# A change to a kernel

A Trainium2 kernel in Tile for eight cores. Each change is traced through the code before it is run; then its result is given, and at the end why.

## The inputs

From the reference program:

~~~python
kernel_name = 'mk_sandwich_d1_jaxref_r8_e04fa8'
_drawn_inputs = setup_float32
def setup_float32(seed: int=0):
    np.random.seed(seed)
    _w = jnp.asarray
    def _L0_attn_setup():
        import jax, jax.numpy as jnp
        import numpy as np
        DIM = 256
        HIDDEN = 256
        HEADS = 4
        HD = HIDDEN // HEADS
        EPS = 1e-06
        BATCH = 4
        SEQ = 256
        key = jax.random.key(0)
        k0, k1, k2, k3 = jax.random.split(key, 4)
        s = 0.02
        x = jax.random.normal(k0, (BATCH, SEQ, DIM), dtype=jnp.float32)
        W_in = jax.random.normal(k1, (HIDDEN, DIM), dtype=jnp.float32) * s
        W_gate = jax.random.normal(k2, (4 * HIDDEN, HIDDEN), dtype=jnp.float32) * s
        b_gate = jnp.zeros((4 * HIDDEN,), dtype=jnp.float32)
        rms_w = jnp.ones((HD,), dtype=jnp.float32)
        W_out = jax.random.normal(k3, (DIM, HIDDEN), dtype=jnp.float32) * s
        return {'x': x, 'W_in': W_in, 'W_gate': W_gate, 'b_gate': b_gate, 'rms_w': rms_w, 'W_out': W_out}
    _L0_attn_in = _L0_attn_setup()
    def _L0_ffn_setup():
        import jax, jax.numpy as jnp
        import numpy as np
        ALPHA = 1.702
        LIMIT = 7.0
        TOP_K = 4
        B, S, H = (1, 128, 256)
        E, D = (16, 256)
        key = jax.random.key(0)
        ks = jax.random.split(key, 7)
        s = 0.02
        return {'hidden_states': jax.random.normal(ks[0], (B, S, H), dtype=jnp.float32), 'router_weight': jax.random.normal(ks[1], (E, H), dtype=jnp.float32) * s, 'router_bias': jax.random.normal(ks[2], (E,), dtype=jnp.float32) * s, 'gate_up_proj': jax.random.normal(ks[3], (E, H, 2 * D), dtype=jnp.float32) * s, 'gate_up_proj_bias': jax.random.normal(ks[4], (E, 2 * D), dtype=jnp.float32) * s, 'down_proj': jax.random.normal(ks[5], (E, D, H), dtype=jnp.float32) * s, 'down_proj_bias': jax.random.normal(ks[6], (E, H), dtype=jnp.float32) * s}
    _L0_ffn_in = _L0_ffn_setup()
    _d = {'L0_attn_x': _L0_attn_in['x'], 'L0_attn_W_in': _L0_attn_in['W_in'], 'L0_attn_W_gate': _L0_attn_in['W_gate'], 'L0_attn_b_gate': _L0_attn_in['b_gate'], 'L0_attn_rms_w': _L0_attn_in['rms_w'], 'L0_attn_W_out': _L0_attn_in['W_out'], 'L0_ffn_router_weight': _L0_ffn_in['router_weight'], 'L0_ffn_router_bias': _L0_ffn_in['router_bias'], 'L0_ffn_gate_up_proj': _L0_ffn_in['gate_up_proj'], 'L0_ffn_gate_up_proj_bias': _L0_ffn_in['gate_up_proj_bias'], 'L0_ffn_down_proj': _L0_ffn_in['down_proj'], 'L0_ffn_down_proj_bias': _L0_ffn_in['down_proj_bias']}
    _x0 = _d['L0_attn_x']
    _d['L0_attn_x'] = jax.random.normal(jax.random.fold_in(jax.random.key(0), 1), (16, 256, 256), dtype=_x0.dtype)
    del _x0
    return _d
def setup_float32(seed=0):
    import zlib
    import numpy as np
    out = dict(_drawn_inputs(seed))
    spreads = {'L0_attn_b_gate': (0.0, 0.1), 'L0_attn_rms_w': (1.0, 0.2)}
    factors = {}
    for name, (base, spread) in spreads.items():
        noise = np.random.default_rng([zlib.crc32(name.encode()), seed]).standard_normal(out[name].shape)
        drawn = base * np.exp(spread * noise) if base else spread * noise
        out[name] = jnp.asarray(drawn.astype(out[name].dtype))
    for name, factor in factors.items():
        out[name] = (out[name] * factor).astype(out[name].dtype)
    return out
def setup_inputs():
    return {k: jnp.asarray(v).astype(jnp.bfloat16) for k, v in setup_float32(0).items()}
~~~

## The kernel

This version passes the check below.

~~~python
from concourse import mybir, bass
from concourse.masks import make_identity
dt = mybir.dt
AF = mybir.ActivationFunctionType
OP = mybir.AluOpType
AX = mybir.AxisListType.X
BF, F32, F32R = dt.bfloat16, dt.float32, dt.float32r
E = 16
C7 = 11.91392
def input_shard_spec():
    return {"L0_attn_x": (("core_a", "core_b", "hbm"), None, None)}
def kernel(tc, ins, outs):
    import math
    nc = tc.nc
    V, S, G, T, D = nc.vector, nc.scalar, nc.gpsimd, nc.tensor, nc.sync
    c7 = 11.914 / (1.0 + math.exp(-11.914))
    with (
        tc.sbuf_pool(name="const", bufs=1) as cp,
        tc.sbuf_pool(name="wts", bufs=1) as wp,
        tc.sbuf_pool(name="act", bufs=1) as ap,
        tc.tile_pool(name="dram", bufs=1, space=bass.MemoryType.DRAM) as dp,
    ):
        x_sb = cp.tile([128, 4, 256], BF, name="x_sb")
        D.dma_start(x_sb[:], ins["L0_attn_x"][:].flatten_outer_dims().rearrange("(n p) d -> p n d", p=128))
        win = cp.tile([128, 2, 256], BF, name="win")
        D.dma_start(win[:], ins["L0_attn_W_in"][:].rearrange("(k p) d -> p k d", p=128))
        wg = cp.tile([128, 4, 2, 256], BF, name="wg")
        wg_src = ins["L0_attn_W_gate"][:].rearrange("(hp two t j) h -> hp two j t h", hp=2, two=2, t=4)
        for hp in range(2):
            for two in range(2):
                D.dma_start(wg[64 * two:64 * two + 64, :, hp, :], wg_src[hp, two])
        wout = cp.tile([128, 2, 256], BF, name="wout")
        D.dma_start(wout[:], ins["L0_attn_W_out"][:].rearrange("(k p) d -> p k d", p=128))
        small = cp.tile([9, 128], BF, name="small")
        bg_src = ins["L0_attn_b_gate"][:].rearrange("(hp two t j) -> hp t two j", hp=2, two=2, t=4)
        for hp in range(2):
            G.dma_start(small[4 * hp:4 * hp + 4, :].rearrange("t (two j) -> t two j", two=2), bg_src[hp])
        rms = ins["L0_attn_rms_w"][:].rearrange("(o j) -> o j", o=1)
        G.dma_start(small[8:9, 0:64], rms)
        G.dma_start(small[8:9, 64:128], rms)
        gub = cp.tile([16, 512], BF, name="gub")
        G.dma_start(gub[:], ins["L0_ffn_gate_up_proj_bias"][:])
        db = cp.tile([16, 256], BF, name="db")
        G.dma_start(db[:], ins["L0_ffn_down_proj_bias"][:])
        wr = cp.tile([16, 256], BF, name="wr")
        G.dma_start(wr[:], ins["L0_ffn_router_weight"][:])
        br = cp.tile([1, 16], BF, name="br")
        G.dma_start(br[:], ins["L0_ffn_router_bias"][:].rearrange("(o e) -> o e", o=1))
        wgu, wd = [], []
        gu_src = ins["L0_ffn_gate_up_proj"][:].rearrange("e (k p) n -> e p k n", p=128)
        d_src = ins["L0_ffn_down_proj"][:].rearrange("e (k p) n -> e p k n", p=128)
        for e in range(E):
            a = wp.tile([128, 2, 512], BF, name=f"wgu{e}")
            D.dma_start(a[:], gu_src[e])
            b = wp.tile([128, 2, 256], BF, name=f"wd{e}")
            D.dma_start(b[:], d_src[e])
            wgu.append(a)
            wd.append(b)
        idf = cp.tile([128, 128], F32, name="idf")
        make_identity(nc, idf[:])
        idb = cp.tile([128, 128], BF, name="idb")
        V.tensor_copy(idb[:], idf[:])
        bo32 = cp.tile([128, 128], F32, name="bo32")
        V.memset(bo32[:], 0.0)
        V.memset(bo32[0:64, 0:64], 1.0 / 64)
        V.memset(bo32[64:128, 64:128], 1.0 / 64)
        bones = cp.tile([128, 128], F32R, name="bones")
        V.tensor_copy(bones[:], bo32[:])
        on32 = cp.tile([1, 128], F32, name="on32")
        V.memset(on32[:], 1.0)
        ones = cp.tile([1, 128], F32R, name="ones")
        V.tensor_copy(ones[:], on32[:])
        eps5 = cp.tile([128, 1], F32, name="eps5")
        V.memset(eps5[:], 1e-5)
        eps6 = cp.tile([128, 1], F32, name="eps6")
        V.memset(eps6[:], 1e-6)
        brr = cp.tile([1, 16], F32R, name="brr")
        V.tensor_copy(brr[:], br[:])
        def stats(src_of, nm):
            mv = ap.tile([128, 4, 2], F32, name="mv" + nm)
            for n in range(4):
                st = ap.tile([128, 6], F32, name=f"st{nm}{n}")
                V.bn_stats(st[:], src_of(n))
                V.bn_aggr(mv[:, n, :], st[:])
            rs = ap.tile([128, 4], F32, name="rs" + nm)
            ln = ap.tile([128, 4], F32, name="ln" + nm)
            S.activation(ln[:], mv[:, :, 1], AF.Ln, bias=eps5[:])
            S.activation(rs[:], ln[:], AF.Exp, scale=-0.5)
            return mv, rs
        with tc.psum_pool(name="psA", bufs=8) as pa:
            def bank(dtype=F32, n=512):
                return pa.tile([128, n], dtype, name="bk", tag="bk")
            winT = cp.tile([128, 2, 256], F32R, name="winT")
            woutT = cp.tile([128, 2, 256], F32R, name="woutT")
            wgT = cp.tile([128, 2, 8, 128], F32R, name="wgT")
            p = bank(BF, 1024)
            for k in range(2):
                for m in range(2):
                    T.transpose(p[:, (k * 2 + m) * 128:(k * 2 + m + 1) * 128], win[:, m, k * 128:(k + 1) * 128], idb[:])
            V.tensor_copy(winT[:].rearrange("p k h -> p (k h)"), p[:, 0:512])
            mv1, rs1 = stats(lambda n: x_sb[:, n, :], "1")
            xn = ap.tile([128, 4, 256], F32, name="xn")
            for n in range(4):
                V.tensor_scalar(xn[:, n, :], x_sb[:, n, :], mv1[:, n, 0:1], rs1[:, n:n + 1], op0=OP.subtract, op1=OP.mult)
            for k in range(2):
                p = bank(BF, 1024)
                for m in range(8):
                    T.transpose(p[:, m * 128:(m + 1) * 128], wg[:, m // 2, m % 2, k * 128:(k + 1) * 128], idb[:])
                S.activation(wgT[:, k].rearrange("p m j -> p (m j)"), p[:], AF.Copy)
            xnT = ap.tile([128, 2, 512], F32R, name="xnT")
            for k in range(2):
                p = bank()
                for n in range(4):
                    T.transpose(p[:, n * 128:(n + 1) * 128], xn[:, n, k * 128:(k + 1) * 128], idf[:])
                V.tensor_copy(xnT[:, k, :], p[:])
            p = bank(BF, 1024)
            T.transpose(p[:, 0:9], small[:], idb[0:9, 0:9])
            sv = cp.tile([128, 9], F32, name="sv")
            V.tensor_copy(sv[:], p[:, 0:9])
            svh = cp.tile([128, 9], F32, name="svh")
            V.tensor_scalar(svh[:], sv[:], 0.5, None, op0=OP.mult)
            xpT = ap.tile([128, 2, 512], F32R, name="xpT")
            for m in range(2):
                p = bank()
                for k in range(2):
                    T.matmul(p[:], winT[:, k, m * 128:(m + 1) * 128], xnT[:, k, :], start=(k == 0), stop=(k == 1))
                V.tensor_copy(xpT[:, m, :], p[:])
            c_all = ap.tile([128, 2, 512], F32, name="c_all")
            to = ap.tile([128, 2, 512], F32, name="to")
            def gate(t, hp):
                p = bank()
                for k in range(2):
                    T.matmul(p[:], wgT[:, k, t * 2 + hp, :], xpT[:, k, :], start=(k == 0), stop=(k == 1))
                return p
            for hp in range(2):
                gf = ap.tile([128, 512], F32, name=f"gf{hp}")
                gi = ap.tile([128, 512], F32, name=f"gi{hp}")
                gc = ap.tile([128, 512], F32, name=f"gc{hp}")
                p = gate(1, hp)
                S.activation(gf[:], p[:], AF.Tanh, scale=0.5, bias=svh[:, hp * 4 + 1:hp * 4 + 2])
                V.tensor_scalar(gf[:], gf[:], 0.5, 0.5, op0=OP.mult, op1=OP.add)
                p = gate(0, hp)
                S.activation(gi[:], p[:], AF.Exp, bias=sv[:, hp * 4:hp * 4 + 1])
                p = gate(3, hp)
                S.activation(gc[:], p[:], AF.Tanh, bias=sv[:, hp * 4 + 3:hp * 4 + 4])
                V.tensor_tensor(gi[:], gi[:], gc[:], op=OP.mult)
                for b in range(2):
                    sl = slice(b * 256, (b + 1) * 256)
                    V.tensor_tensor_scan(c_all[:, hp, sl], gf[:, sl], gi[:, sl], 0.0, op0=OP.mult, op1=OP.add)
            for hp in range(2):
                p = gate(2, hp)
                S.activation(to[:, hp, :], p[:], AF.Tanh, scale=0.5, bias=svh[:, hp * 4 + 2:hp * 4 + 3])
            p = bank(BF, 1024)
            for k in range(2):
                for m in range(2):
                    T.transpose(p[:, (k * 2 + m) * 128:(k * 2 + m + 1) * 128], wout[:, m, k * 128:(k + 1) * 128], idb[:])
            V.tensor_scalar(woutT[:].rearrange("p k h -> p (k h)"), p[:, 0:512], 0.5, None, op0=OP.mult)
            rr = ap.tile([128, 2, 512], F32, name="rr")
            for hp in range(2):
                c2 = ap.tile([128, 512], F32R, name=f"c2{hp}")
                V.tensor_tensor(c2[:], c_all[:, hp, :], c_all[:, hp, :], op=OP.mult)
                p = bank()
                T.matmul(p[:], bones[:], c2[:], start=True, stop=True)
                S.activation(rr[:, hp, :], p[:], AF.Ln, bias=eps6[:])
            for hp in range(2):
                S.activation(rr[:, hp, :], rr[:, hp, :], AF.Exp, scale=-0.5)
            hT = ap.tile([128, 2, 512], F32R, name="hT")
            for hp in range(2):
                V.tensor_tensor(rr[:, hp, :], rr[:, hp, :], c_all[:, hp, :], op=OP.mult)
                S.activation(rr[:, hp, :], rr[:, hp, :], AF.Tanh, scale=sv[:, 8:9])
                V.scalar_tensor_tensor(hT[:, hp, :], to[:, hp, :], 1.0, rr[:, hp, :], op0=OP.add, op1=OP.mult)
            ao = []
            for n2 in range(2):
                p = bank()
                for n in range(2):
                    for k in range(2):
                        T.matmul(p[:, n * 256:(n + 1) * 256], hT[:, k, (n2 * 2 + n) * 128:(n2 * 2 + n + 1) * 128], woutT[:, k, :],
                                 start=(k == 0), stop=(k == 1))
                ao.append(p)
            aov = lambda n: ao[n // 2][:, (n % 2) * 256:(n % 2 + 1) * 256]
            mv2, rs2 = stats(aov, "2")
            x1 = ap.tile([128, 4, 256], F32, name="x1")
            for n in range(4):
                V.tensor_scalar(x1[:, n, :], aov(n), mv2[:, n, 0:1], rs2[:, n:n + 1], op0=OP.subtract, op1=OP.mult)
                V.tensor_tensor(x1[:, n, :], x1[:, n, :], x_sb[:, n, :], op=OP.add)
            mv3, rs3 = stats(lambda n: x1[:, n, :], "3")
            for n in range(4):
                V.tensor_scalar(xn[:, n, :], x1[:, n, :], mv3[:, n, 0:1], rs3[:, n:n + 1], op0=OP.subtract, op1=OP.mult)
            zr = ap.tile([128, 2, 512], F32R, name="zr")
            zb = ap.tile([128, 2, 512], BF, name="zb")
            for k in range(2):
                p = bank()
                for n in range(4):
                    T.transpose(p[:, n * 128:(n + 1) * 128], xn[:, n, k * 128:(k + 1) * 128], idf[:])
                V.tensor_copy(zb[:, k, :], p[:])
                S.activation(zr[:, k, :], p[:], AF.Copy)
            p = bank(BF, 1024)
            for k in range(2):
                T.transpose(p[:, k * 16:(k + 1) * 16], wr[:, k * 128:(k + 1) * 128], idb[0:16, 0:16])
            wrT = cp.tile([128, 2, 16], F32R, name="wrT")
            V.tensor_copy(wrT[:].rearrange("p k e -> p (k e)"), p[:, 0:32])
            p = bank(BF, 1024)
            gv = gub[:].rearrange("e (kd p two) -> e two kd p", kd=2, two=2)
            for gu in range(2):
                for kd in range(2):
                    T.transpose(p[:, (gu * 2 + kd) * 16:(gu * 2 + kd + 1) * 16], gv[:, gu, kd, :], idb[0:16, 0:16])
            bgate = cp.tile([128, 2, 16], F32, name="bgate")
            V.tensor_scalar(bgate[:].rearrange("p k e -> p (k e)"), p[:, 0:32], 1.702, None, op0=OP.mult)
            bup = cp.tile([128, 2, 16], F32, name="bup")
            V.tensor_scalar(bup[:].rearrange("p k e -> p (k e)"), p[:, 32:64], 1.0, None, op0=OP.add)
            p = bank()
            for n in range(4):
                o = p[:, n * 16:(n + 1) * 16]
                for k in range(2):
                    T.matmul(o, zr[:, k, n * 128:(n + 1) * 128], wrT[:, k, :], start=(k == 0), stop=False)
                T.matmul(o, ones[:], brr[:], start=False, stop=True)
            lg = ap.tile([128, 4, 16], F32, name="lg")
            V.tensor_copy(lg[:].rearrange("p n e -> p (n e)"), p[:, 0:64])
            m8 = ap.tile([128, 4, 8], F32, name="m8")
            for n in range(4):
                V.max(m8[:, n, :], lg[:, n, :])
            ex = ap.tile([128, 4, 16], F32, name="ex")
            V.tensor_tensor(ex[:], lg[:], m8[:, :, 0:1].broadcast_to([128, 4, 16]), op=OP.subtract)
            S.activation(ex[:], ex[:], AF.Exp)
            V.tensor_tensor(lg[:], lg[:], m8[:, :, 3:4].broadcast_to([128, 4, 16]), op=OP.is_ge)
            V.tensor_tensor(ex[:], ex[:], lg[:], op=OP.mult)
            sm = ap.tile([128, 4], F32, name="sm")
            V.tensor_reduce(sm[:], ex[:], op=OP.add, axis=AX)
            V.reciprocal(sm[:], sm[:])
            V.tensor_tensor(ex[:], ex[:], sm[:].unsqueeze(2).broadcast_to([128, 4, 16]), op=OP.mult)
            p = bank()
            for n in range(4):
                T.transpose(p[0:16, n * 128:(n + 1) * 128], ex[:, n, :], idf[:])
            scT = ap.tile([16, 512], BF, name="scT")
            V.tensor_copy(scT[:], p[0:16, :])
            scr = dp.tile([16, 512], BF, name="scr")
            D.dma_start(scr[:], scT[:])
            sbc = ap.tile([128, 16, 512], BF, name="sbc")
            for q in range(4):
                D.dma_start(sbc[:, q * 4:(q + 1) * 4, :], scr[q * 4:(q + 1) * 4, :].partition_broadcast(128))
        with (
            tc.psum_pool(name="po", bufs=1) as po,
            tc.psum_pool(name="pg", bufs=3) as pg,
            tc.sbuf_pool(name="moe", bufs=3) as mp,
        ):
            acc = [po.tile([128, 2, 256], F32, name=f"acc{i}") for i in range(2)]
            for n in range(4):
                T.matmul(acc[n // 2][:, n % 2, :], scT[:, n * 128:(n + 1) * 128], db[:], start=(n % 2 == 0), stop=False, skip_group_check=True)
            def down(e, a):
                for n in range(4):
                    for k in range(2):
                        T.matmul(acc[n // 2][:, n % 2, :], a[:, k, n * 128:(n + 1) * 128], wd[e][:, k, :],
                                 start=False, stop=(e == E - 1 and k == 1), skip_group_check=True)
            prev = None
            for e in range(E):
                w = wgu[e][:].rearrange("p k (c two) -> p k two c", two=2)
                pt = []
                for gu in range(2):
                    p = pg.tile([128, 2, 512], F32, name="gu", tag="gu")
                    for m in range(2):
                        for k in range(2):
                            T.matmul(p[:, m, :], w[:, k, gu, m * 128:(m + 1) * 128], zb[:, k, :], start=(k == 0), stop=(k == 1))
                    pt.append(p)
                g = mp.tile([128, 2, 512], BF, name="g", tag="g")
                u = mp.tile([128, 2, 512], BF, name="u", tag="u")
                for m in range(2):
                    S.activation(g[:, m, :], pt[0][:, m, :], AF.Silu, scale=1.702, bias=bgate[:, m, e:e + 1])
                for m in range(2):
                    S.activation(u[:, m, :], pt[1][:, m, :], AF.Identity, bias=bup[:, m, e:e + 1])
                V.tensor_scalar(g[:], g[:], c7, 1.0 / 1.702, op0=OP.min, op1=OP.mult)
                V.tensor_scalar(u[:], u[:], 8.0, -6.0, op0=OP.min, op1=OP.max)
                V.tensor_tensor(g[:], g[:], u[:], op=OP.mult)
                a = mp.tile([128, 2, 512], BF, name="a", tag="a")
                V.tensor_tensor(a[:], g[:], sbc[:, e:e + 1, :].broadcast_to([128, 2, 512]), op=OP.mult)
                if prev is not None:
                    down(e - 1, prev)
                prev = a
            down(E - 1, prev)
            mv4, rs4 = stats(lambda n: acc[n // 2][:, n % 2, :], "4")
            y = ap.tile([128, 4, 256], F32, name="y")
            ob = ap.tile([128, 4, 256], BF, name="ob")
            for n in range(4):
                V.tensor_scalar(y[:, n, :], acc[n // 2][:, n % 2, :], mv4[:, n, 0:1], rs4[:, n:n + 1], op0=OP.subtract, op1=OP.mult)
                V.tensor_tensor(ob[:, n, :], y[:, n, :], x1[:, n, :], op=OP.add)
            every = ap.tile([128, 8, 1024], BF, name="every")
            obf = ob[:].rearrange("p n d -> p (n d)")
            with tc.collective(replica_groups=[list(range(8))], shared_outs=[every[:]], sems=1) as cc:
                (recv,) = cc.sems
                cc.remote_dma_broadcast_einops(every[:], obf, remote_sem=recv, repeat="R p f -> S p R f")
                cc.wait_inc(recv, 16, acquire=[every[:]])
            D.dma_start(outs[0][:].flatten_outer_dims().rearrange("(r n p) d -> p r n d", r=8, p=128),
                        every[:].rearrange("p r (n d) -> p r n d", n=4))
~~~

## The check

Each version is built for the chip and then run in the instruction-level simulator with its race detector on. The run must end, and the outputs must be finite and agree with the reference within bounds. A version can fail by a data race, a semaphore race, a deadlock, NaN or inf, wrong values, a read of memory that it has not written, or a refusal by the build. The simulator fills memory that was never written with NaN and refuses most reads of bytes that still belong to an earlier tile. Tile gives a tile its slot at its first write; tiles of one tag take their slots in the order in which the code first writes them, while other ready work may be reordered; a deadlock over slots is found when the kernel is built. The race detector takes semaphore waits and drains, with what follows from them, as order. Queue order serves between TensorE's matmuls and transposes, except in the row-tile case below; on another engine it does not order a compute instruction's write after an earlier compute instruction's read, whatever the distance. It also counts as data races, when nothing orders them, two engines on one PSUM bank and 32-partition quadrant, reads included; two matmuls from different row tiles of one tiling mode into one bank and quadrant; and two Pool instructions in which different Q7 cores both read or both write the same 16 partitions, the cores being counted from each operand's start partition. A wait on an engine's compute instruction covers its earlier compute instructions. Most reads of SBUF or PSUM bytes last written under another tensor's name are refused, padding included.

## Change 1, to the kernel above

~~~diff
--- before.py
+++ after.py
@@ -1,16 +1,16 @@
 from concourse import mybir, bass
 from concourse.masks import make_identity
+import math
 dt = mybir.dt
 AF = mybir.ActivationFunctionType
 OP = mybir.AluOpType
 AX = mybir.AxisListType.X
 BF, F32, F32R = dt.bfloat16, dt.float32, dt.float32r
 E = 16
-C7 = 11.91392
+LAG = 3
 def input_shard_spec():
     return {"L0_attn_x": (("core_a", "core_b", "hbm"), None, None)}
 def kernel(tc, ins, outs):
-    import math
     nc = tc.nc
     V, S, G, T, D = nc.vector, nc.scalar, nc.gpsimd, nc.tensor, nc.sync
     c7 = 11.914 / (1.0 + math.exp(-11.914))
@@ -18,10 +18,19 @@
         tc.sbuf_pool(name="const", bufs=1) as cp,
         tc.sbuf_pool(name="wts", bufs=1) as wp,
         tc.sbuf_pool(name="act", bufs=1) as ap,
+        tc.sbuf_pool(name="moe", bufs=6) as mp,
         tc.tile_pool(name="dram", bufs=1, space=bass.MemoryType.DRAM) as dp,
+        tc.psum_pool(name="pa", bufs=3) as pa,
+        tc.psum_pool(name="pg", bufs=4) as pg,
+        tc.psum_pool(name="po", bufs=1) as po,
     ):
-        x_sb = cp.tile([128, 4, 256], BF, name="x_sb")
-        D.dma_start(x_sb[:], ins["L0_attn_x"][:].flatten_outer_dims().rearrange("(n p) d -> p n d", p=128))
+        def abank(dtype=F32, n=512):
+            return pa.tile([128, n], dtype, name="at", tag="at")
+        def gbank(dtype=F32, n=512):
+            return pg.tile([128, n], dtype, name="gu", tag="gu")
+        x_src = ins["L0_attn_x"][:].rearrange("b (n p) d -> b p n d", p=128)
+        x_sb = [cp.tile([128, 2, 256], BF, name=f"x_sb{b}") for b in range(2)]
+        D.dma_start(x_sb[0][:], x_src[0])
         win = cp.tile([128, 2, 256], BF, name="win")
         D.dma_start(win[:], ins["L0_attn_W_in"][:].rearrange("(k p) d -> p k d", p=128))
         wg = cp.tile([128, 4, 2, 256], BF, name="wg")
@@ -31,6 +40,27 @@
                 D.dma_start(wg[64 * two:64 * two + 64, :, hp, :], wg_src[hp, two])
         wout = cp.tile([128, 2, 256], BF, name="wout")
         D.dma_start(wout[:], ins["L0_attn_W_out"][:].rearrange("(k p) d -> p k d", p=128))
+        D.dma_start(x_sb[1][:], x_src[1])
+        wz = cp.tile([128, 256], BF, name="wz")
+        V.memset(wz[:], 0.0)
+        idf = cp.tile([128, 128], F32, name="idf")
+        make_identity(nc, idf[:])
+        idb = cp.tile([128, 128], BF, name="idb")
+        V.tensor_copy(idb[:], idf[:])
+        idr = cp.tile([128, 128], F32R, name="idr")
+        V.tensor_copy(idr[:], idf[:])
+        ho32 = cp.tile([128, 2], F32, name="ho32")
+        V.memset(ho32[:], 0.0)
+        V.memset(ho32[0:64, 0:1], 1.0 / 64)
+        V.memset(ho32[64:128, 1:2], 1.0 / 64)
+        hones = cp.tile([128, 2], F32R, name="hones")
+        V.tensor_copy(hones[:], ho32[:])
+        on32 = cp.tile([1, 128], F32, name="on32")
+        V.memset(on32[:], 1.0)
+        ones = cp.tile([1, 128], F32R, name="ones")
+        V.tensor_copy(ones[:], on32[:])
+        mhalf = cp.tile([128, 8], F32, name="mhalf")
+        V.memset(mhalf[:], -0.5)
         small = cp.tile([9, 128], BF, name="small")
         bg_src = ins["L0_attn_b_gate"][:].rearrange("(hp two t j) -> hp t two j", hp=2, two=2, t=4)
         for hp in range(2):
@@ -40,12 +70,12 @@
         G.dma_start(small[8:9, 64:128], rms)
         gub = cp.tile([16, 512], BF, name="gub")
         G.dma_start(gub[:], ins["L0_ffn_gate_up_proj_bias"][:])
-        db = cp.tile([16, 256], BF, name="db")
-        G.dma_start(db[:], ins["L0_ffn_down_proj_bias"][:])
         wr = cp.tile([16, 256], BF, name="wr")
         G.dma_start(wr[:], ins["L0_ffn_router_weight"][:])
         br = cp.tile([1, 16], BF, name="br")
         G.dma_start(br[:], ins["L0_ffn_router_bias"][:].rearrange("(o e) -> o e", o=1))
+        db = cp.tile([16, 256], BF, name="db")
+        G.dma_start(db[:], ins["L0_ffn_down_proj_bias"][:])
         wgu, wd = [], []
         gu_src = ins["L0_ffn_gate_up_proj"][:].rearrange("e (k p) n -> e p k n", p=128)
         d_src = ins["L0_ffn_down_proj"][:].rearrange("e (k p) n -> e p k n", p=128)
@@ -56,237 +86,268 @@
             D.dma_start(b[:], d_src[e])
             wgu.append(a)
             wd.append(b)
-        idf = cp.tile([128, 128], F32, name="idf")
-        make_identity(nc, idf[:])
-        idb = cp.tile([128, 128], BF, name="idb")
-        V.tensor_copy(idb[:], idf[:])
-        bo32 = cp.tile([128, 128], F32, name="bo32")
-        V.memset(bo32[:], 0.0)
-        V.memset(bo32[0:64, 0:64], 1.0 / 64)
-        V.memset(bo32[64:128, 64:128], 1.0 / 64)
-        bones = cp.tile([128, 128], F32R, name="bones")
-        V.tensor_copy(bones[:], bo32[:])
-        on32 = cp.tile([1, 128], F32, name="on32")
-        V.memset(on32[:], 1.0)
-        ones = cp.tile([1, 128], F32R, name="ones")
-        V.tensor_copy(ones[:], on32[:])
-        eps5 = cp.tile([128, 1], F32, name="eps5")
-        V.memset(eps5[:], 1e-5)
-        eps6 = cp.tile([128, 1], F32, name="eps6")
-        V.memset(eps6[:], 1e-6)
-        brr = cp.tile([1, 16], F32R, name="brr")
-        V.tensor_copy(brr[:], br[:])
+        def rsqrt(out, src, eps, shape, nm):
+            t = ap.tile(shape, F32, name="vt" + nm)
+            V.tensor_scalar(t[:], src, eps, None, op0=OP.add)
+            n = 1
+            for s in shape[1:]:
+                n *= s
+            G.tensor_tensor(out, t[:], mhalf[:, 0:n], op=OP.pow)
         def stats(src_of, nm):
-            mv = ap.tile([128, 4, 2], F32, name="mv" + nm)
-            for n in range(4):
+            mv = ap.tile([128, 2, 2], F32, name="mv" + nm)
+            for n in range(2):
                 st = ap.tile([128, 6], F32, name=f"st{nm}{n}")
                 V.bn_stats(st[:], src_of(n))
                 V.bn_aggr(mv[:, n, :], st[:])
-            rs = ap.tile([128, 4], F32, name="rs" + nm)
-            ln = ap.tile([128, 4], F32, name="ln" + nm)
-            S.activation(ln[:], mv[:, :, 1], AF.Ln, bias=eps5[:])
-            S.activation(rs[:], ln[:], AF.Exp, scale=-0.5)
+            rs = ap.tile([128, 2], F32, name="rs" + nm)
+            rsqrt(rs[:], mv[:, :, 1], 1e-5, [128, 2], nm)
             return mv, rs
-        with tc.psum_pool(name="psA", bufs=8) as pa:
-            def bank(dtype=F32, n=512):
-                return pa.tile([128, n], dtype, name="bk", tag="bk")
-            winT = cp.tile([128, 2, 256], F32R, name="winT")
-            woutT = cp.tile([128, 2, 256], F32R, name="woutT")
-            wgT = cp.tile([128, 2, 8, 128], F32R, name="wgT")
-            p = bank(BF, 1024)
+        p = gbank()
+        for i in range(14):
+            T.matmul(p[:, 0:256], wz[:, 0:128], wz[:], start=True, stop=True)
+        winT = cp.tile([128, 2, 256], F32R, name="winT")
+        woutT = cp.tile([128, 2, 256], F32R, name="woutT")
+        wgT = cp.tile([128, 2, 8, 128], F32R, name="wgT")
+        sv = cp.tile([128, 9], F32, name="sv")
+        svh = cp.tile([128, 9], F32, name="svh")
+        wrT = cp.tile([128, 2, 16], F32R, name="wrT")
+        brr = cp.tile([1, 16], F32R, name="brr")
+        bgate = cp.tile([128, 2, 16], F32, name="bgate")
+        bup = cp.tile([128, 2, 16], F32, name="bup")
+        def prep_win():
+            p = gbank(BF, 1024)
             for k in range(2):
                 for m in range(2):
                     T.transpose(p[:, (k * 2 + m) * 128:(k * 2 + m + 1) * 128], win[:, m, k * 128:(k + 1) * 128], idb[:])
-            V.tensor_copy(winT[:].rearrange("p k h -> p (k h)"), p[:, 0:512])
-            mv1, rs1 = stats(lambda n: x_sb[:, n, :], "1")
-            xn = ap.tile([128, 4, 256], F32, name="xn")
-            for n in range(4):
-                V.tensor_scalar(xn[:, n, :], x_sb[:, n, :], mv1[:, n, 0:1], rs1[:, n:n + 1], op0=OP.subtract, op1=OP.mult)
-            for k in range(2):
-                p = bank(BF, 1024)
-                for m in range(8):
-                    T.transpose(p[:, m * 128:(m + 1) * 128], wg[:, m // 2, m % 2, k * 128:(k + 1) * 128], idb[:])
-                S.activation(wgT[:, k].rearrange("p m j -> p (m j)"), p[:], AF.Copy)
-            xnT = ap.tile([128, 2, 512], F32R, name="xnT")
-            for k in range(2):
-                p = bank()
-                for n in range(4):
-                    T.transpose(p[:, n * 128:(n + 1) * 128], xn[:, n, k * 128:(k + 1) * 128], idf[:])
-                V.tensor_copy(xnT[:, k, :], p[:])
-            p = bank(BF, 1024)
+            S.activation(winT[:].rearrange("p k h -> p (k h)"), p[:, 0:512], AF.Copy)
+        def prep_wg(k):
+            p = gbank(BF, 1024)
+            for m in range(8):
+                T.transpose(p[:, m * 128:(m + 1) * 128], wg[:, m // 2, m % 2, k * 128:(k + 1) * 128], idb[:])
+            S.activation(wgT[:, k].rearrange("p m j -> p (m j)"), p[:], AF.Copy)
+        def prep_sv():
+            p = gbank(BF, 1024)
             T.transpose(p[:, 0:9], small[:], idb[0:9, 0:9])
-            sv = cp.tile([128, 9], F32, name="sv")
             V.tensor_copy(sv[:], p[:, 0:9])
-            svh = cp.tile([128, 9], F32, name="svh")
             V.tensor_scalar(svh[:], sv[:], 0.5, None, op0=OP.mult)
-            xpT = ap.tile([128, 2, 512], F32R, name="xpT")
-            for m in range(2):
-                p = bank()
-                for k in range(2):
-                    T.matmul(p[:], winT[:, k, m * 128:(m + 1) * 128], xnT[:, k, :], start=(k == 0), stop=(k == 1))
-                V.tensor_copy(xpT[:, m, :], p[:])
-            c_all = ap.tile([128, 2, 512], F32, name="c_all")
-            to = ap.tile([128, 2, 512], F32, name="to")
-            def gate(t, hp):
-                p = bank()
-                for k in range(2):
-                    T.matmul(p[:], wgT[:, k, t * 2 + hp, :], xpT[:, k, :], start=(k == 0), stop=(k == 1))
-                return p
-            for hp in range(2):
-                gf = ap.tile([128, 512], F32, name=f"gf{hp}")
-                gi = ap.tile([128, 512], F32, name=f"gi{hp}")
-                gc = ap.tile([128, 512], F32, name=f"gc{hp}")
-                p = gate(1, hp)
-                S.activation(gf[:], p[:], AF.Tanh, scale=0.5, bias=svh[:, hp * 4 + 1:hp * 4 + 2])
-                V.tensor_scalar(gf[:], gf[:], 0.5, 0.5, op0=OP.mult, op1=OP.add)
-                p = gate(0, hp)
-                S.activation(gi[:], p[:], AF.Exp, bias=sv[:, hp * 4:hp * 4 + 1])
-                p = gate(3, hp)
-                S.activation(gc[:], p[:], AF.Tanh, bias=sv[:, hp * 4 + 3:hp * 4 + 4])
-                V.tensor_tensor(gi[:], gi[:], gc[:], op=OP.mult)
-                for b in range(2):
-                    sl = slice(b * 256, (b + 1) * 256)
-                    V.tensor_tensor_scan(c_all[:, hp, sl], gf[:, sl], gi[:, sl], 0.0, op0=OP.mult, op1=OP.add)
-            for hp in range(2):
-                p = gate(2, hp)
-                S.activation(to[:, hp, :], p[:], AF.Tanh, scale=0.5, bias=svh[:, hp * 4 + 2:hp * 4 + 3])
-            p = bank(BF, 1024)
+        def prep_rest():
+            p = gbank(BF, 1024)
             for k in range(2):
                 for m in range(2):
                     T.transpose(p[:, (k * 2 + m) * 128:(k * 2 + m + 1) * 128], wout[:, m, k * 128:(k + 1) * 128], idb[:])
             V.tensor_scalar(woutT[:].rearrange("p k h -> p (k h)"), p[:, 0:512], 0.5, None, op0=OP.mult)
-            rr = ap.tile([128, 2, 512], F32, name="rr")
-            for hp in range(2):
-                c2 = ap.tile([128, 512], F32R, name=f"c2{hp}")
-                V.tensor_tensor(c2[:], c_all[:, hp, :], c_all[:, hp, :], op=OP.mult)
-                p = bank()
-                T.matmul(p[:], bones[:], c2[:], start=True, stop=True)
-                S.activation(rr[:, hp, :], p[:], AF.Ln, bias=eps6[:])
-            for hp in range(2):
-                S.activation(rr[:, hp, :], rr[:, hp, :], AF.Exp, scale=-0.5)
-            hT = ap.tile([128, 2, 512], F32R, name="hT")
-            for hp in range(2):
-                V.tensor_tensor(rr[:, hp, :], rr[:, hp, :], c_all[:, hp, :], op=OP.mult)
-                S.activation(rr[:, hp, :], rr[:, hp, :], AF.Tanh, scale=sv[:, 8:9])
-                V.scalar_tensor_tensor(hT[:, hp, :], to[:, hp, :], 1.0, rr[:, hp, :], op0=OP.add, op1=OP.mult)
-            ao = []
-            for n2 in range(2):
-                p = bank()
-                for n in range(2):
-                    for k in range(2):
-                        T.matmul(p[:, n * 256:(n + 1) * 256], hT[:, k, (n2 * 2 + n) * 128:(n2 * 2 + n + 1) * 128], woutT[:, k, :],
-                                 start=(k == 0), stop=(k == 1))
-                ao.append(p)
-            aov = lambda n: ao[n // 2][:, (n % 2) * 256:(n % 2 + 1) * 256]
-            mv2, rs2 = stats(aov, "2")
-            x1 = ap.tile([128, 4, 256], F32, name="x1")
-            for n in range(4):
-                V.tensor_scalar(x1[:, n, :], aov(n), mv2[:, n, 0:1], rs2[:, n:n + 1], op0=OP.subtract, op1=OP.mult)
-                V.tensor_tensor(x1[:, n, :], x1[:, n, :], x_sb[:, n, :], op=OP.add)
-            mv3, rs3 = stats(lambda n: x1[:, n, :], "3")
-            for n in range(4):
-                V.tensor_scalar(xn[:, n, :], x1[:, n, :], mv3[:, n, 0:1], rs3[:, n:n + 1], op0=OP.subtract, op1=OP.mult)
-            zr = ap.tile([128, 2, 512], F32R, name="zr")
-            zb = ap.tile([128, 2, 512], BF, name="zb")
-            for k in range(2):
-                p = bank()
-                for n in range(4):
-                    T.transpose(p[:, n * 128:(n + 1) * 128], xn[:, n, k * 128:(k + 1) * 128], idf[:])
-                V.tensor_copy(zb[:, k, :], p[:])
-                S.activation(zr[:, k, :], p[:], AF.Copy)
-            p = bank(BF, 1024)
+            p = gbank(BF, 1024)
             for k in range(2):
                 T.transpose(p[:, k * 16:(k + 1) * 16], wr[:, k * 128:(k + 1) * 128], idb[0:16, 0:16])
-            wrT = cp.tile([128, 2, 16], F32R, name="wrT")
-            V.tensor_copy(wrT[:].rearrange("p k e -> p (k e)"), p[:, 0:32])
-            p = bank(BF, 1024)
             gv = gub[:].rearrange("e (kd p two) -> e two kd p", kd=2, two=2)
             for gu in range(2):
                 for kd in range(2):
-                    T.transpose(p[:, (gu * 2 + kd) * 16:(gu * 2 + kd + 1) * 16], gv[:, gu, kd, :], idb[0:16, 0:16])
-            bgate = cp.tile([128, 2, 16], F32, name="bgate")
-            V.tensor_scalar(bgate[:].rearrange("p k e -> p (k e)"), p[:, 0:32], 1.702, None, op0=OP.mult)
-            bup = cp.tile([128, 2, 16], F32, name="bup")
-            V.tensor_scalar(bup[:].rearrange("p k e -> p (k e)"), p[:, 32:64], 1.0, None, op0=OP.add)
-            p = bank()
-            for n in range(4):
+                    o = 32 + (gu * 2 + kd) * 16
+                    T.transpose(p[:, o:o + 16], gv[:, gu, kd, :], idb[0:16, 0:16])
+            V.tensor_copy(wrT[:].rearrange("p k e -> p (k e)"), p[:, 0:32])
+            V.tensor_scalar(bgate[:].rearrange("p k e -> p (k e)"), p[:, 32:64], 1.702, None, op0=OP.mult)
+            V.tensor_scalar(bup[:].rearrange("p k e -> p (k e)"), p[:, 64:96], 1.0, None, op0=OP.add)
+            V.tensor_copy(brr[:], br[:])
+        x1s, zbs, scTs, sbcs = [None, None], [None, None], [None, None], [None, None]
+        def attn(b):
+            t_ = f"_{b}"
+            x = x_sb[b]
+            mv1, rs1 = stats(lambda n: x[:, n, :], "1" + t_)
+            if b == 0:
+                prep_win()
+                prep_wg(0)
+                prep_wg(1)
+                prep_sv()
+            yield
+            xn = ap.tile([128, 2, 256], F32, name="xn" + t_)
+            p = abank()
+            for n in range(2):
+                V.tensor_scalar(xn[:, n, :], x[:, n, :], mv1[:, n, 0:1], rs1[:, n:n + 1], op0=OP.subtract, op1=OP.mult)
+            for k in range(2):
+                for n in range(2):
+                    T.transpose(p[:, k * 256 + n * 128:k * 256 + (n + 1) * 128], xn[:, n, k * 128:(k + 1) * 128], idf[:])
+            xnT = ap.tile([128, 2, 256], F32R, name="xnT" + t_)
+            V.tensor_copy(xnT[:].rearrange("p k t -> p (k t)"), p[:])
+            yield
+            p = abank()
+            for m in range(2):
+                for k in range(2):
+                    T.matmul(p[:, m * 256:(m + 1) * 256], winT[:, k, m * 128:(m + 1) * 128], xnT[:, k, :], start=(k == 0), stop=(k == 1))
+            xpT = ap.tile([128, 2, 256], F32R, name="xpT" + t_)
+            V.tensor_copy(xpT[:].rearrange("p k t -> p (k t)"), p[:])
+            yield
+            def gate(t):
+                p = abank()
+                for hp in range(2):
+                    for k in range(2):
+                        T.matmul(p[:, hp * 256:(hp + 1) * 256], wgT[:, k, t * 2 + hp, :], xpT[:, k, :], start=(k == 0), stop=(k == 1))
+                return p
+            gf = ap.tile([128, 2, 256], F32, name="gf" + t_)
+            gi = ap.tile([128, 2, 256], F32, name="gi" + t_)
+            gc = ap.tile([128, 2, 256], F32, name="gc" + t_)
+            go = ap.tile([128, 2, 256], F32, name="go" + t_)
+            c = ap.tile([128, 2, 256], F32, name="c" + t_)
+            c2 = ap.tile([128, 2, 256], F32R, name="c2" + t_)
+            pf, pi, pc = gate(1), gate(0), gate(3)
+            pm = None
+            for hp in range(2):
+                sl = slice(hp * 256, (hp + 1) * 256)
+                S.activation(gf[:, hp, :], pf[:, sl], AF.Tanh, scale=0.5, bias=svh[:, hp * 4 + 1:hp * 4 + 2])
+                S.activation(gc[:, hp, :], pc[:, sl], AF.Tanh, bias=sv[:, hp * 4 + 3:hp * 4 + 4])
+                S.activation(gi[:, hp, :], pi[:, sl], AF.Exp, bias=sv[:, hp * 4:hp * 4 + 1])
+            for hp in range(2):
+                V.tensor_scalar(gf[:, hp, :], gf[:, hp, :], 0.5, 0.5, op0=OP.mult, op1=OP.add)
+                V.tensor_tensor(gi[:, hp, :], gi[:, hp, :], gc[:, hp, :], op=OP.mult)
+                V.tensor_tensor_scan(c[:, hp, :], gf[:, hp, :], gi[:, hp, :], 0.0, op0=OP.mult, op1=OP.add)
+                V.tensor_tensor(c2[:, hp, :], c[:, hp, :], c[:, hp, :], op=OP.mult)
+                if hp == 0:
+                    yield
+            po_ = gate(2)
+            for hp in range(2):
+                S.activation(go[:, hp, :], po_[:, hp * 256:(hp + 1) * 256], AF.Tanh, scale=0.5, bias=svh[:, hp * 4 + 2:hp * 4 + 3])
+            if b == 0:
+                prep_rest()
+            yield
+            pm = abank()
+            for hp in range(2):
+                for n in range(2):
+                    T.matmul(pm[:, hp * 4 + n * 2:hp * 4 + n * 2 + 2], c2[:, hp, n * 128:(n + 1) * 128], hones[:], start=True, stop=True)
+            rc = ap.tile([128, 2, 2, 2], F32R, name="rc" + t_)
+            for hp in range(2):
+                rsqrt(rc[:, hp], pm[:, hp * 4:hp * 4 + 4], 1e-6, [128, 4], f"c{hp}" + t_)
+            yield
+            pr = abank()
+            for hp in range(2):
+                for n in range(2):
+                    T.matmul(pr[:, hp * 256 + n * 128:hp * 256 + (n + 1) * 128],
+                             rc[:, hp, n, :].unsqueeze(2).broadcast_to([128, 2, 64]), idr[:], start=True, stop=True)
+            hT = ap.tile([128, 2, 256], F32R, name="hT" + t_)
+            for hp in range(2):
+                V.tensor_tensor(c[:, hp, :], c[:, hp, :], pr[:, hp * 256:(hp + 1) * 256], op=OP.mult)
+                S.activation(c[:, hp, :], c[:, hp, :], AF.Tanh, scale=sv[:, 8:9])
+                V.scalar_tensor_tensor(hT[:, hp, :], go[:, hp, :], 1.0, c[:, hp, :], op0=OP.add, op1=OP.mult)
+            yield
+            p = abank()
+            for n in range(2):
+                for k in range(2):
+                    T.matmul(p[:, n * 256:(n + 1) * 256], hT[:, k, n * 128:(n + 1) * 128], woutT[:, k, :], start=(k == 0), stop=(k == 1))
+            mv2, rs2 = stats(lambda n: p[:, n * 256:(n + 1) * 256], "2" + t_)
+            yield
+            x1 = ap.tile([128, 2, 256], F32, name="x1" + t_)
+            x1s[b] = x1
+            for n in range(2):
+                V.tensor_scalar(x1[:, n, :], p[:, n * 256:(n + 1) * 256], mv2[:, n, 0:1], rs2[:, n:n + 1], op0=OP.subtract, op1=OP.mult)
+                V.tensor_tensor(x1[:, n, :], x1[:, n, :], x[:, n, :], op=OP.add)
+            mv3, rs3 = stats(lambda n: x1[:, n, :], "3" + t_)
+            yield
+            for n in range(2):
+                V.tensor_scalar(xn[:, n, :], x1[:, n, :], mv3[:, n, 0:1], rs3[:, n:n + 1], op0=OP.subtract, op1=OP.mult)
+            p = abank()
+            for k in range(2):
+                for n in range(2):
+                    T.transpose(p[:, k * 256 + n * 128:k * 256 + (n + 1) * 128], xn[:, n, k * 128:(k + 1) * 128], idf[:])
+            zb = ap.tile([128, 2, 256], BF, name="zb" + t_)
+            zr = ap.tile([128, 2, 256], F32R, name="zr" + t_)
+            zbs[b] = zb
+            V.tensor_copy(zb[:].rearrange("p k t -> p (k t)"), p[:])
+            S.activation(zr[:].rearrange("p k t -> p (k t)"), p[:], AF.Copy)
+            yield
+            p = abank()
+            for n in range(2):
                 o = p[:, n * 16:(n + 1) * 16]
                 for k in range(2):
                     T.matmul(o, zr[:, k, n * 128:(n + 1) * 128], wrT[:, k, :], start=(k == 0), stop=False)
                 T.matmul(o, ones[:], brr[:], start=False, stop=True)
-            lg = ap.tile([128, 4, 16], F32, name="lg")
-            V.tensor_copy(lg[:].rearrange("p n e -> p (n e)"), p[:, 0:64])
-            m8 = ap.tile([128, 4, 8], F32, name="m8")
-            for n in range(4):
+            lg = ap.tile([128, 2, 16], F32, name="lg" + t_)
+            V.tensor_copy(lg[:].rearrange("p n e -> p (n e)"), p[:, 0:32])
+            m8 = ap.tile([128, 2, 8], F32, name="m8" + t_)
+            for n in range(2):
                 V.max(m8[:, n, :], lg[:, n, :])
-            ex = ap.tile([128, 4, 16], F32, name="ex")
-            V.tensor_tensor(ex[:], lg[:], m8[:, :, 0:1].broadcast_to([128, 4, 16]), op=OP.subtract)
+            ex = ap.tile([128, 2, 16], F32, name="ex" + t_)
+            V.tensor_tensor(ex[:], lg[:], m8[:, :, 0:1].broadcast_to([128, 2, 16]), op=OP.subtract)
             S.activation(ex[:], ex[:], AF.Exp)
-            V.tensor_tensor(lg[:], lg[:], m8[:, :, 3:4].broadcast_to([128, 4, 16]), op=OP.is_ge)
+            V.tensor_tensor(lg[:], lg[:], m8[:, :, 3:4].broadcast_to([128, 2, 16]), op=OP.is_ge)
             V.tensor_tensor(ex[:], ex[:], lg[:], op=OP.mult)
-            sm = ap.tile([128, 4], F32, name="sm")
+            sm = ap.tile([128, 2], F32, name="sm" + t_)
             V.tensor_reduce(sm[:], ex[:], op=OP.add, axis=AX)
             V.reciprocal(sm[:], sm[:])
-            V.tensor_tensor(ex[:], ex[:], sm[:].unsqueeze(2).broadcast_to([128, 4, 16]), op=OP.mult)
-            p = bank()
-            for n in range(4):
+            V.tensor_tensor(ex[:], ex[:], sm[:].unsqueeze(2).broadcast_to([128, 2, 16]), op=OP.mult)
+            yield
+            p = abank()
+            for n in range(2):
                 T.transpose(p[0:16, n * 128:(n + 1) * 128], ex[:, n, :], idf[:])
-            scT = ap.tile([16, 512], BF, name="scT")
-            V.tensor_copy(scT[:], p[0:16, :])
-            scr = dp.tile([16, 512], BF, name="scr")
+            scT = ap.tile([16, 256], BF, name="scT" + t_)
+            scTs[b] = scT
+            V.tensor_copy(scT[:], p[0:16, 0:256])
+            scr = dp.tile([16, 256], BF, name="scr" + t_)
             D.dma_start(scr[:], scT[:])
-            sbc = ap.tile([128, 16, 512], BF, name="sbc")
+            sbc = ap.tile([128, 16, 256], BF, name="sbc" + t_)
+            sbcs[b] = sbc
             for q in range(4):
                 D.dma_start(sbc[:, q * 4:(q + 1) * 4, :], scr[q * 4:(q + 1) * 4, :].partition_broadcast(128))
-        with (
-            tc.psum_pool(name="po", bufs=1) as po,
-            tc.psum_pool(name="pg", bufs=3) as pg,
-            tc.sbuf_pool(name="moe", bufs=3) as mp,
-        ):
-            acc = [po.tile([128, 2, 256], F32, name=f"acc{i}") for i in range(2)]
-            for n in range(4):
-                T.matmul(acc[n // 2][:, n % 2, :], scT[:, n * 128:(n + 1) * 128], db[:], start=(n % 2 == 0), stop=False, skip_group_check=True)
+            yield
+        def ffn(b):
+            zb, sbc, scT = zbs[b], sbcs[b], scTs[b]
+            acc = po.tile([128, 2, 256], F32, name="acc", tag="acc")
+            pend = []
             def down(e, a):
-                for n in range(4):
+                if e == 0:
+                    for n in range(2):
+                        T.matmul(acc[:, n, :], scT[:, n * 128:(n + 1) * 128], db[:], start=(n == 0), stop=False, skip_group_check=True)
+                for n in range(2):
                     for k in range(2):
-                        T.matmul(acc[n // 2][:, n % 2, :], a[:, k, n * 128:(n + 1) * 128], wd[e][:, k, :],
+                        T.matmul(acc[:, n, :], a[:, k, n * 128:(n + 1) * 128], wd[e][:, k, :],
                                  start=False, stop=(e == E - 1 and k == 1), skip_group_check=True)
-            prev = None
             for e in range(E):
                 w = wgu[e][:].rearrange("p k (c two) -> p k two c", two=2)
                 pt = []
                 for gu in range(2):
-                    p = pg.tile([128, 2, 512], F32, name="gu", tag="gu")
+                    p = gbank()
                     for m in range(2):
                         for k in range(2):
-                            T.matmul(p[:, m, :], w[:, k, gu, m * 128:(m + 1) * 128], zb[:, k, :], start=(k == 0), stop=(k == 1))
+                            T.matmul(p[:, m * 256:(m + 1) * 256], w[:, k, gu, m * 128:(m + 1) * 128], zb[:, k, :], start=(k == 0), stop=(k == 1))
                     pt.append(p)
-                g = mp.tile([128, 2, 512], BF, name="g", tag="g")
-                u = mp.tile([128, 2, 512], BF, name="u", tag="u")
+                g = mp.tile([128, 2, 256], BF, name="g", tag="g")
+                u = mp.tile([128, 2, 256], BF, name="u", tag="u")
                 for m in range(2):
-                    S.activation(g[:, m, :], pt[0][:, m, :], AF.Silu, scale=1.702, bias=bgate[:, m, e:e + 1])
-                for m in range(2):
-                    S.activation(u[:, m, :], pt[1][:, m, :], AF.Identity, bias=bup[:, m, e:e + 1])
+                    S.activation(g[:, m, :], pt[0][:, m * 256:(m + 1) * 256], AF.Silu, scale=1.702, bias=bgate[:, m, e:e + 1])
+                S.activation(u[:, 0, :], pt[1][:, 0:256], AF.Identity, bias=bup[:, 0, e:e + 1])
+                V.tensor_scalar(u[:, 1, :], pt[1][:, 256:512], bup[:, 1, e:e + 1], 8.0, op0=OP.add, op1=OP.min)
+                V.tensor_scalar(u[:], u[:], 8.0, -6.0, op0=OP.min, op1=OP.max)
                 V.tensor_scalar(g[:], g[:], c7, 1.0 / 1.702, op0=OP.min, op1=OP.mult)
-                V.tensor_scalar(u[:], u[:], 8.0, -6.0, op0=OP.min, op1=OP.max)
                 V.tensor_tensor(g[:], g[:], u[:], op=OP.mult)
-                a = mp.tile([128, 2, 512], BF, name="a", tag="a")
-                V.tensor_tensor(a[:], g[:], sbc[:, e:e + 1, :].broadcast_to([128, 2, 512]), op=OP.mult)
-                if prev is not None:
-                    down(e - 1, prev)
-                prev = a
-            down(E - 1, prev)
-            mv4, rs4 = stats(lambda n: acc[n // 2][:, n % 2, :], "4")
-            y = ap.tile([128, 4, 256], F32, name="y")
-            ob = ap.tile([128, 4, 256], BF, name="ob")
-            for n in range(4):
-                V.tensor_scalar(y[:, n, :], acc[n // 2][:, n % 2, :], mv4[:, n, 0:1], rs4[:, n:n + 1], op0=OP.subtract, op1=OP.mult)
-                V.tensor_tensor(ob[:, n, :], y[:, n, :], x1[:, n, :], op=OP.add)
-            every = ap.tile([128, 8, 1024], BF, name="every")
-            obf = ob[:].rearrange("p n d -> p (n d)")
+                a = mp.tile([128, 2, 256], BF, name="a", tag="a")
+                G.tensor_tensor(a[:], g[:], sbc[:, e:e + 1, :].broadcast_to([128, 2, 256]), op=OP.mult)
+                pend.append((e, a))
+                if len(pend) > LAG:
+                    down(*pend.pop(0))
+                yield
+            while pend:
+                down(*pend.pop(0))
+            yield acc
+        def finish(b, acc):
+            t_ = f"_{b}"
+            mv4, rs4 = stats(lambda n: acc[:, n, :], "4" + t_)
+            y = ap.tile([128, 2, 256], F32, name="y" + t_)
+            ob = ap.tile([128, 512], BF, name="ob" + t_)
+            for n in range(2):
+                V.tensor_scalar(y[:, n, :], acc[:, n, :], mv4[:, n, 0:1], rs4[:, n:n + 1], op0=OP.subtract, op1=OP.mult)
+                V.tensor_tensor(ob[:, n * 256:(n + 1) * 256], y[:, n, :], x1s[b][:, n, :], op=OP.add)
+            every = ap.tile([128, 8, 512], BF, name="every" + t_)
             with tc.collective(replica_groups=[list(range(8))], shared_outs=[every[:]], sems=1) as cc:
                 (recv,) = cc.sems
-                cc.remote_dma_broadcast_einops(every[:], obf, remote_sem=recv, repeat="R p f -> S p R f")
+                cc.remote_dma_broadcast_einops(every[:], ob[:], remote_sem=recv, repeat="R p f -> S p R f")
                 cc.wait_inc(recv, 16, acquire=[every[:]])
-            D.dma_start(outs[0][:].flatten_outer_dims().rearrange("(r n p) d -> p r n d", r=8, p=128),
-                        every[:].rearrange("p r (n d) -> p r n d", n=4))
+            D.dma_start(outs[0][:].rearrange("(r b) (n p) d -> b p r n d", b=2, p=128)[b],
+                        every[:].rearrange("p r (n d) -> p r n d", n=2))
+        for _ in attn(0):
+            pass
+        a1 = attn(1)
+        for acc in ffn(0):
+            next(a1, None)
+        for _ in a1:
+            pass
+        finish(0, acc)
+        for acc in ffn(1):
+            pass
+        finish(1, acc)
~~~

### Trace

1. The diff, in order.
 - Constants: `C7` goes, `LAG = 3` comes, `math` moves to module level.
 - Pools: `mp` bufs=6; PSUM `pa` 3, `pg` 4, `po` 1, all open for the whole kernel.
 - `x_sb` becomes two [128,2,256] tiles, with DMAs from `x_src[0]` and `x_src[1]`.
 - New constants: `wz`, `idr`, `ho32`/`hones`, `mhalf`. `bones`, `eps5` and `eps6` go.
 - `rsqrt`: a Vector add, then a Pool `pow`. `stats` covers two blocks.
 - 14 warm-up matmuls go into one `gu` tile; the prep functions use `gu` tiles.
 - `attn(b)` is a generator with per-batch tiles and `at` banks. The head norm goes through `pm`, `rc`, `pr`.
 - `ffn(b)`: one `acc` bank, a queue `pend`, the `a` multiply on Pool, half of `u` on Vector.
 - `finish(b)`: one collective and one output DMA per batch.
 - The driver interleaves `attn(1)` with `ffn(0)`.

2. PSUM space. [128,512] F32 is 2 KiB, one bank, and so is [128,1024] BF. The total is 3 + 4 + 1 = 8 banks, exactly full. In SBUF the pairs replacing `sbc` and `every` keep the old sizes: 2 x 8 KiB for 16 KiB each. `mp` is 3 tags x 6 x 1 KiB = 18 KiB against the old 3 x 3 x 2 KiB = 18 KiB. Space closes.

3. Names. Could a bufs=1 tile be shared by accident? `wp` keeps all 16 `a` tiles live under names `wgu{e}`, so the name makes the slot. The new names carry `_0` or `_1`: `vt1_0`, `vtc0_0`, `st1_00`, `vt4_1`. None repeats.

4. Slots of `at`. Does `pf, pi, pc = gate(1), gate(0), gate(3)` jam three slots? Earlier `at` tiles, the last being the one copied into `xpT`, have all their readers earlier in the code. The three tiles take all slots. `po_ = gate(2)` takes its slot after the ScalarE reads of `pf`, which precede it in code and need only `pf`, `svh` and `sv`. `svh` comes from `prep_sv` on `gu` slots, written earlier. The `woutT` product `p` lives across one yield, and only `attn` uses this pool. No cycle.

5. Slots of `gu`, `a`, `acc`. The warm-up tile has no reader and ends with its 14th matmul. An `ffn` trip takes two `gu` tiles and reads both in that trip. `pend`: at e=0,1,2 it holds 1, 2, 3; at e=3 it reaches 4 and `down(0)` pops; at e=15 `down(12)` pops, and the tail drains 13, 14, 15. At most four `a` tiles await their matmuls against six slots. `acc` of batch 1 is first written in `down(0)` of `ffn(1)`, after `finish(0)` has emitted every read of the old one.

6. Generators. `attn` yields 12 times; `ffn` yields None 16 times and then `acc`, so `next(a1, None)` runs 17 times. `attn(1)` therefore finishes inside, and `zbs[1]`, `sbcs[1]`, `scTs[1]`, `x1s[1]` are set before `ffn(1)`. After each loop the name `acc` holds the last yielded value, the tile. Lambdas over `p` are called inside `stats` at once.

7. Accumulation in `acc`. At e=0 the bias matmul for n=0 has start=True, clearing the bank's bits; n=1 has start=False and overwrites columns 256:512, whose bits are clear. The Trainium skill's PSUM page gives this as a working idiom: only the first matmul in the bank carries the flag, and the columns are disjoint. Everything later adds. In `xpT`, `gate` and the `woutT` product, the second group starts after the first is complete, so clearing its bits loses nothing.

8. Head norm. `pm[:, hp*4+n*2 : +2]` = `c2` block transposed times `hones` [128,2]: per token, the mean of squares of each half of 64. Four groups are complete in one matmul each. `rc[:, hp]` holds (n, half) in the same order as the four columns. Then `rc[:, hp, n, :].unsqueeze(2).broadcast_to([128,2,64])` is a stationary operand of 128 columns, and against `idr` it gives out[m, t] = rc[t, m//64]: the value for head half m//64 at token t. `pr` columns hp*256 + n*128 match `c[:, hp, :]`. Values agree with the old `bones` route.

9. Operands of `rsqrt`. `src` may be PSUM, but only Vector reads it; Pool sees `t`, `mhalf[:, 0:n]` and `out`, all SBUF. n is 2 or 4, within 8. `pow` takes variance plus epsilon, positive, so no NaN. Is the shape legal where `out` is `rc[:, hp]` of [128,2,2] while `t` and `mhalf` are [128,4]? Counts match, 4 and 4, both contiguous, and element order agrees. Whether the builder insists on equal shapes is not shown, and elsewhere the code flattens with `rearrange`. This stays a build risk, as does `pow` on Pool, on which the Trainium skill does not say anything. `rc`, `idr`, `hones` are written as F32R, as the matmuls take them.

10. Two engines on one bank. `pt[1]` is read by ScalarE at 0:256 and by Vector at 256:512, the same bank. A read pair in one bank and quadrant is a collision, but Tile serialises same-bank pairs of different engines within one tensor, so it closes. The `zb`/`zr` reads of one `p` are the same case.

11. Pool pairs. `make_identity`, the `pow` and the `a` multiply all run on tiles starting at partition 0, so each core keeps its own 16 partitions. The `a` multiply reads `g` and `sbc`, both SBUF.

12. First reads. `prep_rest` reads columns 0:96: transposes fill 0:32 and 32:96. `scT` copies 0:256 of rows 0:16, both n written. `pm` columns 0:8 are all written before the two reads. `bgate`, `bup`, `wrT`, `brr` are written in `attn(0)` before the router. `u[:, 1]` is min(x + bias, 8), then clamped again with `u[:, 0]`: the same function as before.

13. Collectives. Each `finish` opens its own with its own `every_b`, `ob_b` and `recv`, waiting 16 as before. All cores run the same order, so no cyclic wait appears. Whether the second `recv` is a new semaphore is not shown; nothing printed makes the two share one. The output view "(r b) (n p) d -> b p r n d" gives row 2r+b, matching the old (r n p) order with n = 2b + n'.

14. Weighing. No race, stale read, slot cycle or wrong index follows from the lines. The remaining doubt is the build: the [128,2,2] output against [128,4] inputs, Pool `pow`, and the 3-D stationary operand with a zero step; after it, the second collective. The riskiest new access is the pair of reads on `pt[1]`, closed by Tile's bank serialisation. The forecast is a pass, with a build refusal as the main alternative.

Verdict before the run: it passes the check (chance of passing: 69 in 100).

### Result

The version was refused by the build.

~~~text
AssertionError: matmul: the stationary operand (lhsT) lowers to [[8, 128], [1, 2], [0, 64]], which must be a [K, M] pattern with exactly one free dimension (got 3 dims including the partition dim); slice or rearrange lhsT so its free dims merge (the compiler back end: "RHS AP can only have one free dimension")
~~~

## Trying a fix

The message refuses a stationary operand that lowers to `[[8, 128], [1, 2], [0, 64]]`. That is `rc[:, hp, n, :].unsqueeze(2).broadcast_to([128, 2, 64])` in the `pr` matmul, a line the change added. A row of `rc` has 2*2*2 = 8 elements, the pair of halves steps by 1, and the 64 copies step by 0. Steps 1 and 0 cannot merge into one free dimension. Step 14 listed this operand only as a doubt. A repair must store the 128 values per token contiguously. Regrouping the view cannot do that; a Vector copy into an F32R tile `rb` can, and it keeps the new head norm. `rc` then becomes a flat F32 tile, so the `pow` operands also agree in shape. The other stationary operands have one free dimension.

~~~diff
--- before.py
+++ after.py
@@ -213,7 +213,9 @@
                 for n in range(2):
                     T.matmul(pm[:, hp * 4 + n * 2:hp * 4 + n * 2 + 2], c2[:, hp, n * 128:(n + 1) * 128], hones[:], start=True, stop=True)
-            rc = ap.tile([128, 2, 2, 2], F32R, name="rc" + t_)
-            for hp in range(2):
-                rsqrt(rc[:, hp], pm[:, hp * 4:hp * 4 + 4], 1e-6, [128, 4], f"c{hp}" + t_)
+            rc = ap.tile([128, 8], F32, name="rc" + t_)
+            for hp in range(2):
+                rsqrt(rc[:, hp * 4:hp * 4 + 4], pm[:, hp * 4:hp * 4 + 4], 1e-6, [128, 4], f"c{hp}" + t_)
+            rb = ap.tile([128, 8, 64], F32R, name="rb" + t_)
+            V.tensor_copy(rb[:], rc[:].unsqueeze(2).broadcast_to([128, 8, 64]))
             yield
             pr = abank()
@@ -221,5 +223,5 @@
                 for n in range(2):
                     T.matmul(pr[:, hp * 256 + n * 128:hp * 256 + (n + 1) * 128],
-                             rc[:, hp, n, :].unsqueeze(2).broadcast_to([128, 2, 64]), idr[:], start=True, stop=True)
+                             rb[:, hp * 4 + n * 2:hp * 4 + n * 2 + 2, :].rearrange("p h j -> p (h j)"), idr[:], start=True, stop=True)
             hT = ap.tile([128, 2, 256], F32R, name="hT" + t_)
             for hp in range(2):
~~~

The slice of `rb` holds two adjacent runs of 64 elements, so it merges to 128 columns with step 1, and column m still carries half m//64 for the same `hp` and `n`. The two `rb` tiles add 4 KiB per partition to roughly 180 KiB, below 208 KiB. No PSUM slot changes. What remains is a fault that the refusal hid: `pow` on Pool in the run, or the two collectives. A pass is likelier. Chance of passing: 73 in 100.

The patched version was refused by the build.

~~~text
ValueError: Unable to balance aps with more than 3 dims for APs out and every_0_1065 with shapes [128, 8, 2, 256] and [128, 16, 1, 256]; aps [[256, 128], [131072, 8], [32768, 2], [1, 256]] and [[4096, 128], [256, 16], [1, 1], [1, 256]]
Generated at kernel.py:343
ant_traceback:   File "test.py", line 546, in test_kernel
_ret = kernel(tc, ins, outs)
File "kernel.py", line 352, in kernel
finish(0, acc)
File "kernel.py", line 343, in finish
D.dma_start(outs[0][:].rearrange("(r b) (n p) d -> b p r n d", b=2, p=128)[b],
I-1071:  SP DMACopy wait:S[DMAHW2_88]>=96 wait:S[DMAHOSTGEN1_88]>=16 wait:S[collective_0_88]>=16 out=[sym_ap(out)] in=[sym_ap(every_0_1065)] queue=qSPDynamicHW mode=Copy oob_is_err=True cce_op=AluOpType.bypass single_packet=False ant_dge_precooked=False  update:S[DMAHW2_88]+=16 layer=timed_kernel
~~~

### A second try, on top of the first

The run shows that the first fault is gone: the build passed both batches of `attn` and stopped at `finish(0, acc)`. A second fault that it hid now shows, in the output DMA of `finish`, which the change rewrote. On the output side, `r` steps 2*256*256 = 131072 and `n` steps 128*256 = 32768 with count 2. Two steps of `n` give 65536, so the two dimensions do not merge and, with `p` and `d`, four remain. On the `every_0` side 512 is 2*256, so they merge to `[256, 16]`, and the balancer would have to split it again. The old DMA covered all four blocks of a core, so its `r` and `n` merged. A repair must keep each DMA to three dimensions. One DMA per `n` does so and keeps the per-batch output; the same line serves `finish(1)`.

~~~diff
--- before.py
+++ after.py
@@ -341,6 +341,7 @@
                 cc.remote_dma_broadcast_einops(every[:], ob[:], remote_sem=recv, repeat="R p f -> S p R f")
                 cc.wait_inc(recv, 16, acquire=[every[:]])
-            D.dma_start(outs[0][:].rearrange("(r b) (n p) d -> b p r n d", b=2, p=128)[b],
-                        every[:].rearrange("p r (n d) -> p r n d", n=2))
+            o_dst = outs[0][:].rearrange("(r b) (n p) d -> b n p r d", b=2, p=128)
+            for n in range(2):
+                D.dma_start(o_dst[b, n], every[:, :, n * 256:(n + 1) * 256])
         for _ in attn(0):
             pass
~~~

Each DMA now pairs `[[256, 128], [131072, 8], [1, 256]]` with `[[4096, 128], [512, 8], [1, 256]]`, three dimensions on both sides. The two `n` write disjoint blocks, and both read `every` after the announced count, so no new race follows. Space is unchanged. `pow` on Pool and the second collective remain untried in the run; they are the main doubts, yet nothing in the code speaks against them. Chance of passing: 76 in 100.

The patched version passed the check.

The last run confirms that both refusals are gone and that `pow` on Pool, the second collective and the new head norm pass; the patched version was not run on a chip. The patch cures both faults. It gives up the direct zero-step operand, adds a copy that needs the `pow` of both `hp`, and splits each batch's output DMA in two. Whether the flattened `rc` was needed was not tested alone. The first try's sentence that a repair must store the 128 values per token contiguously is too strong: the message asks for exactly one free dimension, not for neighbouring elements.

## Why change 1 failed

Two free dimensions merge only when the outer step equals the inner step times the inner count. The zero-step pair fails this, and the first message asks a stationary operand for exactly one free dimension; its 128 columns are not what it objects to. Before the change, `bones[:]` was that operand: a plain square tile, which averaged and repeated in one matmul.

The second message sets the other rule: the build could not balance the two sides of a DMA with more than three dimensions. The same merging test decides it. Before the change, one DMA wrote all four row blocks of every core's share, which left no gap between one core's rows and the next, so `r` and `n` merged on both sides.

On a chip. The build refuses this version, so no program exists and nothing reaches a chip.

The trace in hindsight. Step 8 fell short. It reached the operand, counted "a stationary operand of 128 columns", checked that out[m, t] = rc[t, m//64], and closed on the values, without writing out the [step, count] pairs. Step 14 did name "the 3-D stationary operand with a zero step" as a build doubt, but tested nothing, called the reads on `pt[1]` the riskiest new access and forecast a pass.

Step 13 did the same to the output DMA. It checked that the view gives row 2r+b, and did not count the dimensions left once every second batch is skipped.

Of step 9's doubts, `pow` on Pool is settled: the patched version keeps it and passes. The [128, 2, 2] output against [128, 4] inputs stood before the refused matmul in the code, and the first message does not object to it. The patched version no longer has that shape, so whether it would have passed the whole check is not shown.

To carry over. When a change feeds a broadcast or multi-dimensional view to a matmul as lhsT, or to a DMA, write out its [step, count] pairs and count the dimensions left after merging: one free dimension for lhsT, and at most three in all, the partitions included, on each side of a DMA whose two sides merge differently. Whether a DMA with four dimensions that agree on both sides builds is not shown here. A correct column count or row order is not enough.
